# A change to a kernel

A Trainium2 kernel in raw Bass. Each change is traced through the code before it is run; then its result is given, and at the end why.

## The inputs

From the reference program:

~~~python
kernel_name = 'mk_adaln_attn_ffn_d2_seqx_r4_6bc801'
~~~

The reference program's inputs, by name, type and shape:

~~~text
x: float32 [2, 1024, 256]
itok_B_0_6: int32 [2]
itok_B_0_7: int32 [2]
itok_Sx32_0_1023: int32 [1024, 32]
condB_uprev: float32 [2]
itok_B_0_8: int32 [2]
mask_SxS_bk0: bool [1024, 1024]
mask_Sx32_bk1: bool [1024, 32]
L0_cond_down_w: float32 [8, 256, 128]
L0_cond_down_b: float32 [8, 128]
L0_cond_up_w: float32 [8, 128, 256]
L0_cond_up_b: float32 [8, 256]
L0_cond_ln_g: float32 [8, 256]
L0_cond_ln_b: float32 [8, 256]
L0_attn_key: float32 [4, 256, 256]
L0_attn_value: float32 [4, 256, 256]
L0_attn_time_maa_x: float32 [256]
L0_attn_time_maa_w: float32 [256]
L0_attn_time_maa_k: float32 [256]
L0_attn_time_maa_v: float32 [256]
L0_attn_time_maa_r: float32 [256]
L0_attn_time_maa_w1: float32 [256, 128]
L0_attn_time_maa_w2: float32 [4, 32, 256]
L0_attn_time_decay: float32 [256]
L0_attn_time_decay_w1: float32 [256, 64]
L0_attn_time_decay_w2: float32 [64, 256]
L0_attn_time_faaaa: float32 [4, 64]
L0_attn_W_r: float32 [256, 256]
L0_attn_W_k: float32 [256, 256]
L0_attn_W_v: float32 [256, 256]
L0_attn_W_o: float32 [256, 256]
L0_attn_ln_w: float32 [256]
L0_attn_ln_b: float32 [256]
L0_cond2_W1: float32 [256, 1024]
L0_cond2_b1: float32 [1024]
L0_cond2_W2: float32 [1024, 192]
L0_cond2_b2: float32 [192]
L0_cond2_We: float32 [8, 1024, 64]
L0_cond2_be: float32 [8, 64]
L0_ffn_Wg: float32 [256, 8]
L0_ffn_W1: float32 [8, 256, 1024]
L0_ffn_b1: float32 [8, 1024]
L0_ffn_W2: float32 [8, 1024, 256]
L0_ffn_b2: float32 [8, 256]
L1_cond_Wq: float32 [256, 256]
L1_cond_bq: float32 [256]
L1_cond_Wk: float32 [256, 256]
L1_cond_bk: float32 [256]
L1_cond_Wv: float32 [256, 256]
L1_cond_bv: float32 [256]
L1_cond_Wo: float32 [256, 256]
L1_cond_bo: float32 [256]
L1_attn_Wq: float32 [256, 16, 64]
L1_attn_Wk: float32 [256, 16, 64]
L1_attn_Wv: float32 [256, 16, 64]
L1_attn_Wo: float32 [16, 64, 256]
L1_cond2_W1: float32 [10, 256, 64]
L1_cond2_b1: float32 [10, 64]
L1_cond2_W2: float32 [10, 64, 256]
L1_cond2_b2: float32 [10, 256]
L1_cond2_gamma: float32 [10, 256]
L1_cond2_beta: float32 [10, 256]
L1_ffn_W_r: float32 [256, 256]
L1_ffn_W_k: float32 [256, 256]
L1_ffn_W_v: float32 [256, 256]
L1_ffn_mu_r: float32 [256]
L1_ffn_mu_k: float32 [256]
~~~

## The kernel

This version passes the check below. Parts that the changes do not touch are left out, as marked.

~~~python
from contextlib import ExitStack
import numpy as np
import concourse.bass as bass
from concourse import mybir
F32 = mybir.dt.float32
BF16 = mybir.dt.bfloat16
I32 = mybir.dt.int32
U32 = mybir.dt.uint32
U8 = mybir.dt.uint8
ALU = mybir.AluOpType
ACT = mybir.ActivationFunctionType
AX = mybir.AxisListType
P = 128
B = 2
S = 1024
D = 256
N = B * S
# ... lines 18 to 29 left out
    def wait_ge(self, sem, n):
        if self.had.get(sem, 0) < n:
            self.had[sem] = n
            self.eng.wait_ge(sem, n)
class Chain:
    def __init__(self, sem, w):
        self.sem, self.w, self.n = sem, w, 0
    def step(self, ins):
        ins.then_inc(self.sem, 1)
        self.n += 1
        return self.n
    def after(self, n):
        self.w.wait_ge(self.sem, n)
class Ring:
    def __init__(self, filled, by, banks=range(8)):
        self.sem, self.by, self.banks = filled, by, list(banks)
        self.order, self.at = [], {}
        self.n = {k: 0 for k in by}
    def plan(self, key, eng):
        self.n[eng] += 1
        self.at[key] = (len(self.order), eng, self.n[eng])
        self.order.append(key)
# ... lines 52 to 55 left out
    def emptied(self, key):
        _, eng, n = self.at[key]
        return self.by[eng], n
# ... lines 59 to 61 left out
    def into(self, key):
        return self.by[self.at[key][1]]
class Box:
    pass
def unread(e, K, i, n):
    even = K.ident.bitcast(BF16)
    for _ in range(n):
        e.matmul(K.PS[:, i, :].rearrange("p (a x) -> p a x", a=2), even[:, 0:P], even.unsqueeze(1).broadcast_to([P, 2, 256]), start=True, stop=True)
# ... lines 70 to 101 left out
def adapter(K, tag, k, n_ids, idx0, names, hT, ready, ready_x):
    a, PS, ring, X = K.a, K.PS, K.ring, K.X
# ... lines 104 to 118 left out
    def pool(e, w):
        for b in range(B):
# ... lines 121 to 123 left out
            for t in range(0, TB_, 2):
                e.tensor_tensor(s.xb[:, t:t + 2], X[:, TB_ * b + t:TB_ * b + t + 2, :], s.bub.unsqueeze(1).broadcast_to([P, 2, D]), ALU.add).then_inc(s_xb, 1)
# ... lines 126 to 167 left out
    def dve(e, w, own):
        for b in range(B):
# ... lines 170 to 188 left out
            for t in range(TB_):
                e.tensor_scalar(s.y[:, t, :], s.y[:, t, :], s.mv[:, t, 0:1], s.st[:, 80 + t:81 + t], ALU.subtract, ALU.mult).then_inc(s_norm, 1)
# ... lines 191 to 195 left out
    a, arena = K.a, K.arena
    s_xT, s_x = ([K.sem(f"{n}{b}") for b in range(B)] for n in ("xt", "x"))
    s_w, s_ids = K.sem("tmix_weights"), K.sem("ids")
    K.s_tmix_w = s_w
    K.w1 = arena.up(2 * P).rearrange("p (c n) -> p c n", c=2)
    K.w2 = arena.up(D)
    K.dw1 = arena.up(2 * 64).rearrange("p (c n) -> p c n", c=2)
    K.dw2 = arena.up(D)
    K.Wr, K.Wk, K.Wv, K.Wo = (arena.up(2 * D).rearrange("p (c n) -> p c n", c=2) for _ in range(4))
    K.hT2 = [arena.up(2 * S).rearrange("p (c s) -> p c s", c=2) for _ in range(B)]
    K.mark2 = arena.lo
# ... lines 207 to 211 left out
    K.ad_a = ad
# ... lines 213 to 247 left out
def phase_b(K):
    a, PS, ring, X, cv, arena, ident = K.a, K.PS, K.ring, K.X, K.cv, K.arena, K.ident
    arena.lo = K.mark2
# ... lines 251 to 280 left out
    K.W1c = arena.up(2 * FH).rearrange("p (c n) -> p c n", c=2)
    K.Wc = [flat(z).rearrange("p (f n) -> p f n", f=8) for z in K.hT2]
    K.bc = [arena.up(D), St[0].rearrange("p c n j -> p (c n j)")[:, 0:D]]
    K.Wg = arena.up(16).rearrange("p (c n) -> p c n", c=2)
    Wgb = arena.up(16).rearrange("p (c n) -> p c n", c=2)
    WcT = top0[:, 0:2 * FH].rearrange("p (c f) -> p c f", c=2)
    WcG = K.WcG = st[0][:, 418:490]
    bcT = st[0][:, 490:492]
    s_wt, s_wgb = K.sem("cond2_turned"), K.sem("cond2_gate_bias")
    K.s_cond2_w = s_wc = [K.sem(f"cond2_weights{b}") for b in range(B)]
    xT1 = K.xT1 = [rT[0], kT[0]]
    K.hbs = [top0[:, 4096 * j:4096 * j + 4096] for j in range(2)]
    hb = K.hb = [z.rearrange("p (f s) -> p f s", f=8) for z in K.hbs]
    C1 = K.C1_0 = vtok[0]
# ... lines 295 to 321 left out
        elif s[0] in ("d2", "k", "r"):
# ... lines 323 to 349 left out
        for key in groups[0]:
# ... lines 351 to 369 left out
    K.b_done = K.end = b_done
    def sp(e, w):
# ... lines 372 to 380 left out
        for b in range(B):
# ... lines 382 to 384 left out
            e.dma_start(K.Wc[b][:, :, 0:192], a["L0_cond2_W2"].rearrange("(f p) n -> p f n", f=8)).then_inc(s_wc[b], 16)
            e.dma_start(K.Wc[b][:, :, 192:256], a["L0_cond2_We"].rearrange("e (f p) n -> e p f n", f=8)[bass.ds(r, 1)].rearrange("e p f n -> (e p) f n")).then_inc(s_wc[b], 16)
# ... lines 387 to 389 left out
            e.dma_start(K.bc[b][:, 0:192], a["L0_cond2_b2"].partition_broadcast(P)).then_inc(s_wc[b], 16)
            e.dma_start(K.bc[b][:, 192:256], a["L0_cond2_be"][bass.ds(r, 1)].rearrange("e n -> (e n)").partition_broadcast(P)).then_inc(s_wc[b], 16)
    def pe(e, w):
        def group(key):
            w.wait_ge(*ring.free(key))
            return ring.bank(key)
# ... lines 396 to 415 left out
        def product(tag, b, f, wt):
            src = xf[f]
# ... lines 418 to 478 left out
        def states(b, c):
# ... lines 480 to 484 left out
            for n in range(7):
                for hh in range(2):
                    ch = P * c + 64 * hh
                    h = e.matmul(PS[rows(hh), i, 64 * n:64 * n + 64], kE[b][:, n, ch:ch + 64], vtok[b][:, n, ch:ch + 64], start=True, stop=True)
            h.then_inc(ring.sem, 1)
        def outputs(b, g):
# ... lines 491 to 502 left out
            for n, c, hh in todo:
                ch = P * c + 64 * hh
# ... lines 505 to 517 left out
        def result(b, g):
            for j in (2 * g, 2 * g + 1):
                i = group(("o", b, j))
                if b + j == 0:
                    unread(e, K, i, 4)
                w.wait_ge(*ring.emptied(("yn", b, 1, g)))
                for x in range(2):
                    t = 2 * j + x
                    for k in range(2):
                        h = e.matmul(PS[:, i, D * x:D * x + D], ynT[b][:, k, P * t:P * t + P], Wo[:, k, :], start=k == 0, stop=k == 1)
                h.then_inc(ring.sem, 1)
        def gate():
# ... lines 530 to 551 left out
        def condition(q, t):
            i = group(("co", q, t))
            for f in range(8):
                w.wait_ge(*ring.emptied(("ch", q, f)))
# ... lines 556 to 595 left out
    def act(e, w, own):
        def group(key):
            w.wait_ge(*ring.filled(key))
            return ring.bank(key)
        for name, b, *s in ORDER:
# ... lines 601 to 606 left out
            elif name in ("k", "r"):
# ... lines 608 to 610 left out
                for n, c in NC:
                    key = (name, b, c, n)
                    e.copy(dst[:, c, 512 * n:512 * n + 512], PS[:, group(key), :]).then_inc(ring.into(key), 1)
# ... lines 614 to 625 left out
            elif name == "v":
                for j in range(4):
                    key = ("v", b, j)
                    e.copy(vtok[b][:, 2 * j:2 * j + 2, :], PS[:, group(key), :].rearrange("p (a c) -> p a c", a=2)).then_inc(ring.into(key), 1)
            elif name == "L" and s[0] > 16:
                h, c = s
                for hh in range(2):
# ... lines 633 to 635 left out
                    if h == 64:
                        e.copy(block(b, c, hh)[0:64, :, 64:128], ps[0:64, :, 0, :]).then_inc(ring.into(key), 1)
                        continue
                    own.step(e.copy(block(b, c, hh)[0:32, :, 32:64], ps[0:32, :, 0, :]))
                    e.copy(block(b, c, hh)[64:96, :, 96:128], ps[64:96, :, 1, :]).then_inc(ring.into(key), 1)
            elif name == "kE":
                if not b:
                    e.activation(st[0][:, 416:417], ident[:, 0:1], ACT.Sqrt)
                for c, g in CN:
                    key = ("kE", b, c, g)
                    e.copy(kE[b][:, 4 * g:4 * g + 4, P * c:P * c + P], PS[:, group(key), :].rearrange("p (t x) -> p t x", t=4)).then_inc(ring.into(key), 1)
            elif name == "y":
                g, = s
                for hh in range(2):
# ... lines 650 to 652 left out
                    e.copy(ytok[b][:, 4 * g:4 * g + 4, :].rearrange("p n (c hh j) -> p n c hh j", c=2, hh=2)[:, :, :, hh, :], PS[:, group(key), :].rearrange("p (n c j) -> p n c j", n=4, c=2)).then_inc(ring.into(key), 1)
# ... lines 654 to 662 left out
            elif name == "h":
                q, f = s
                key = ("ch", q, f)
                e.activation(hb[q][:, f, :], PS[:, group(key), :], ACT.Gelu, bias=K.cvec[:, CB1 + f:CB1 + f + 1]).then_inc(ring.into(key), 1)
            elif name == "S" and b and s[0]:
                e.activation(st[1][:, 416:417], ident[:, 0:1], ACT.Sqrt)
    def dve(e, w, own):
        def group(key):
            w.wait_ge(*ring.filled(key))
            return ring.bank(key)
        def then(ins):
            own.after(own.step(ins))
        def mix(b):
# ... lines 676 to 681 left out
            e.tensor_tensor(xx[:, :, 1:S], hT[:, :, 0:S - 1], hT[:, :, 1:S], ALU.subtract).then_inc(s_bx, 1)
# ... lines 683 to 699 left out
        def grow(b, h, c):
# ... lines 701 to 706 left out
            e.tensor_tensor(up, up, Wh[:, :, 0:1].broadcast_to([P, S // (2 * h), h]), ALU.mult).then_inc(s_rE, 1)
# ... lines 708 to 727 left out
        def stats(b, g):
# ... lines 729 to 735 left out
            mean, var, t1, t2 = (z[:, o + 16 * g:o + 16 * g + 16] for o in (192, 256, 352, 384))
# ... lines 737 to 743 left out
        def scale(b, g):
# ... lines 745 to 749 left out
            e.tensor_tensor(yg, yg, z[:, 320 + 16 * g:336 + 16 * g].unsqueeze(2).broadcast_to([P, 16, 64]), ALU.mult).then_inc(s_yn, 1)
        for name, b, *s in ORDER:
# ... lines 752 to 757 left out
            elif name == "D":
# ... lines 759 to 761 left out
                for g in range(2):
                    for hh in range(2):
                        key = ("D", b, c, g, hh)
                        e.tensor_tensor(block(b, c, hh)[:, 4 * g:4 * g + 4, :], PS[:, group(key), :].rearrange("p (n t) -> p n t", n=4), ident.unsqueeze(1).broadcast_to([P, 4, P]), ALU.mult).then_inc(ring.into(key), 1)
            elif name == "L":
                h, c = s
                grow(b, h, c)
                if h <= 16:
                    li = LEVELS.index(h)
                    mask = K.lmask[:, 64 * li:64 * li + 64].rearrange("p (m j) -> p m j", j=h).unsqueeze(1)
                    for hh in range(2):
# ... lines 773 to 777 left out
                        out = block(b, c, hh).rearrange("p n (m two j) -> p n m two j", two=2, j=h)[:, :, :, 1, :]
                        ps = PS[:, group(key), :].rearrange("p (n m j) -> p n m j", n=8, j=h)
                        e.copy_predicated(out, mask.broadcast_to([P, 8, 64 // h, h]), ps).then_inc(ring.into(key), 1)
# ... lines 781 to 790 left out
            elif name == "G":
                e.tensor_copy(WcG, PS[:, group("G"), 0:72]).then_inc(ring.into("G"), 1)
# ... lines 793 to 797 left out
            elif name == "co":
                q, t = s
                key = ("co", q, t)
                w.wait_ge(s_wc[0], 80)
                e.tensor_tensor(C1[:, 4 * q + t, :], PS[:, group(key), 0:D], K.bc[0], ALU.add).then_inc(ring.into(key), 1)
    def pool(e, w, own):
# ... lines 804 to 806 left out
        for name, b, *s in ORDER:
# ... lines 808 to 820 left out
            elif name == "L":
# ... lines 822 to 828 left out
                Wh = Wl[b][h][:, c].rearrange("p (m two) -> p m two", two=2)
                w.wait_ge(*ring.filled(("L", b, h, c, 1)))
                e.tensor_tensor(low, low, Wh[:, :, 1:2].broadcast_to([P, S // (2 * h), h]), ALU.mult).then_inc(s_kF, 1)
    return sp, pe, act, dve, pool
def phase_d(K):
    a, PS, ring, X, cvec, arena, ident, kslot = K.a, K.PS, K.ring, K.X, K.cvec, K.arena, K.ident, K.kslot
    nc = K.nc
    W1c, Wc, bc, Wg = K.W1c, K.Wc, K.bc, K.Wg
    K.LB = LB = nc.dram_tensor("prior", (S, S), F32, kind="Internal").ap()
    LBt = LB.rearrange("q k -> (q k)").rearrange("(g s m p) -> g m s p", s=4, m=P, p=P)
    C1d = nc.dram_tensor("rows", (N, D), F32, kind="Internal").ap()
    Ye = nc.dram_tensor("ye", ((E - 1) * CAP, D), F32, kind="Internal").ap()
    Yl = nc.dram_tensor("yl", (CAP, D), F32, kind="Internal").ap()
    Ya = nc.dram_tensor("ya", (E * CAP, D), F32, kind="Internal").ap()
# ... lines 843 to 848 stand in the diff
    xr0, xr1 = (flat(z) for z in xT1)
    lbt, lbw = (z.rearrange("p f n -> p (f n)") for z in Wc)
    b2e = arena.span(m2, m2 + 2048).up(E * D)
    arena.lo = m2 + 8192
    CN = [z.bitcast(BF16).rearrange("p (g x) -> p g x", g=4) for z in (arena.up(1024), arena.span(K.hi0 - 1024, K.hi0).up(1024))]
    arena.lo = m2 + 9344
    late = arena.up(2048)
    gt = [late[:, D * j:D * j + D] for j in range(8)]
# ... lines 857 to 861 left out
    pkf, pkh, pkm_f = arena.up(256), arena.up(256), arena.up(256)
    pkl, pkt = arena.up(P).bitcast(BF16), arena.up(P).bitcast(BF16)
    oneT = [z.bitcast(BF16).rearrange("p (g x) -> p g x", x=32) for z in (pm, arena.up(2048))]
# ... lines 865 to 873 stand in the diff
        at[0] += n
        return rt[:, at[0] - n:at[0]]
    def v8(z):
        return z.rearrange("p (t e) -> p t e", e=8)
# ... lines 878 to 880 left out
    LG, V1, PQ = ra(144), ra(128), ra(256)
# ... lines 882 to 888 left out
    GI, IDX = kt(I32), ra(32).bitcast(I32)
# ... lines 890 to 892 left out
    oneP = [z.bitcast(BF16).rearrange("p (g x) -> p g x", x=P) for z in (late[:, 0:1024], late[:, 1024:2048], more)]
    xgT = [xr0[:, 1024 * j:1024 * j + 1024].rearrange("p (c s) -> p c s", c=2) for j in range(2)]
    ye = [xr1[:, 1024 * j:1024 * j + 1024].rearrange("p (t c) -> p t c", t=4) for j in range(2)]
    COUNTS = {q: range(3 * q - 3, min(3 * q, 16)) for q in range(1, 7)}
    FORMS = {3: 0, 4: 1, 5: 2, 7: 3}
    N_PRIOR = 4
# ... lines 899 to 905 stand in the diff
                ring.plan(("ch", q, f), "act")
# ... lines 907 to 917 stand in the diff
    EARLY = 3
    for q in range(E + 1):
        if q < E:
            for c in range(2):
                ring.plan(("xgT", q, c), "act")
            for f in range(8):
                if q == E - 1 and f == EARLY:
                    plan_out("eo", q - 1)
                ring.plan(("eh", q, f), "act")
            for g in COUNTS.get(q, ()):
                ring.plan(("count", g), "act")
# ... lines 929 to 935 stand in the diff
        K.sem("d_" + n) for n in ("top", "pexp", "oh", "lo", "hi", "hi_place", "hi_tile", "gi", "combine"))
    s_w1 = [K.sem(f"d_w1_{j}") for j in range(2)]
    s_w2 = [K.sem(f"d_w2_{j}") for j in range(2)]
# ... lines 939 to 941 left out
    K.s_lb, K.s_comb = s_lb, s_comb
    def experts_done(w):
        w.wait_ge(*ring.emptied(("eo", E - 1, 2)))
        w.wait_ge(*ring.emptied(("eh", E - 1, 7)))
        w.wait_ge(s_yl, 16)
        w.wait_ge(s_ye[0], 32 * E // 2)
        w.wait_ge(s_ye[1], 32 * (E // 2 - 1))
    def store_last(e, w):
        w.wait_ge(s_yl, 16)
        e.dma_start(Ya[CAP * (E - 1):CAP * E, :], Yl).then_inc(s_ye[(E - 1) % 2], 16)
    K.store_last = store_last
# ... lines 953 to 957 left out
    K.experts_done, K.combined, K.lb_done = experts_done, combined, lb_done
    K.d_last = [ring.emptied(("eo", E - 1, 2)), ring.emptied(("eh", E - 1, 7))]
# ... lines 960 to 962 left out
    K.end = d_end
    def sp(e, w):
# ... lines 965 to 971 left out
        def put(r):
            w.wait_ge(s_diff, r + 1)
            e.dma_start(LBt[4 * r:4 * r + 4].rearrange("g m s p -> m (g s) p"), lbt.rearrange("m (x p) -> m x p", p=P)).then_inc(s_lb, 16)
# ... lines 975 to 983 stand in the diff
            if q == 1:
                e.dma_start(b2e, a["L0_ffn_b2"].rearrange("e c -> (e c)").partition_broadcast(P)).then_inc(s_b2, 16)
                e.dma_start(pki, a["idxT"]).then_inc(s_pk, 16)
                e.dma_start(pkm, a["imaskT"]).then_inc(s_pk, 16)
        for q in range(E + 1):
# ... lines 989 to 991 left out
            if q:
                w.wait_ge(*ring.emptied(("eo", q - 1, 2)))
                y = ye[(q - 1) % 2]
                if q == E:
                    e.dma_start(Yl.rearrange("(t p) c -> p t c", p=P), y).then_inc(s_yl, 16)
# ... lines 997 to 1006 left out
    def pe(e, w):
        def group(key):
            w.wait_ge(*ring.free(key))
            return ring.bank(key)
        def turned(key, srcs):
            i = group(key)
            for j, src in enumerate(srcs):
                h = e.transpose(PS[:, i, P * j:P * j + P], src, ident)
            h.then_inc(ring.sem, 1)
        def hidden(tag, q, src, s0, wt, fs=range(8)):
            for f in fs:
                i = group((tag, q, f))
# ... lines 1019 to 1026 stand in the diff
                        w.wait_ge(*ring.emptied((tag[0] + "h", q, f)))
                        h = e.matmul(PS[:, i, D * j:D * j + D], src[:, f, P * (t + j):P * (t + j) + P], wt[:, f, :], start=f == 0, stop=f == 7)
                h.then_inc(ring.sem, 1)
        def logits(q):
            i = group(("logits", q))
            w.wait_ge(*ring.emptied(("cT", q, 1)))
            for t in range(4):
                s0 = 512 * (q % 2) + P * t
                for k in range(2):
# ... lines 1036 to 1046 stand in the diff
            for f in range(8):
                h = e.matmul(PS[:, i, 0:D], hb[1][:, f, P * t:P * t + P], Wc[1][:, f, :], start=f == 0, stop=f == 7)
            h.then_inc(ring.sem, 1)
        def places():
            i = group("places")
# ... lines 1052 to 1055 left out
            for t in range(16):
                h = e.matmul(at[:, :, t + 1:17, :], oneb, OH[:, :, t:t + 1, :].broadcast_to([P, 2, 16 - t, 8]), start=False, stop=t == 15)
            h.then_inc(ring.sem, 1)
        def slots():
            i = group("slots")
            w.wait_ge(s_hi_p, 1)
            w.wait_ge(s_hi_t, 1)
            for k in range(2):
                w.wait_ge(s_lo, k + 1)
                for t in range(NT):
                    h = e.matmul(PS[:, i, 0:64], lo1[:, k, t, :], hi2[:, 16 * k + t].rearrange("p two j -> p (two j)"), start=k + t == 0, stop=k + t == NT)
            h.then_inc(ring.sem, 1)
        def count(g):
# ... lines 1069 to 1071 left out
            for x in range(16):
                r = 32 * (x % 4)
                h = e.matmul(PS[r:r + 32, i, P * (x // 4):P * (x // 4) + P], oneT[g // 8][:, 16 * (g % 8) + x, :], oneP[g % 3][:, x, :], start=True, stop=True)
            h.then_inc(ring.sem, 1)
        w.wait_ge(K.s_cond2_w[1], 64)
        for name, q in COND:
            if name == "ch":
# ... lines 1079 to 1089 stand in the diff
            elif name == "gate":
                gate(q)
            elif name == "logits":
                logits(q)
            elif name == "places":
                places()
            else:
                slots()
# ... lines 1098 to 1104 stand in the diff
                w.wait_ge(s_w1[q % 2], 16 * (q // 2) + 16)
                w.wait_ge(*ring.emptied(("xgT", q, 1)))
                hidden("eh", q, xgT[q % 2], 0, exw[q % 2][0], range(EARLY if q == E - 1 else 8))
                for g in COUNTS.get(q, ()):
                    count(g)
            if q:
                w.wait_ge(s_w2[(q - 1) % 2], 16 * ((q - 1) // 2) + 16)
                result("eo", q - 1, hb[(q - 1) % 2], exw[(q - 1) % 2][1])
            if q == E - 1:
                hidden("eh", q, xgT[q % 2], 0, exw[q % 2][0], range(EARLY, 8))
    def act(e, w, own):
        def group(key):
            w.wait_ge(*ring.filled(key))
            return ring.bank(key)
        def logs(q):
            if q in FORMS:
                w.wait_ge(s_form, 2 * FORMS[q] + 2)
                e.activation(lbw, lbw, ACT.Ln).then_inc(s_log, 1)
        for q in range(2, 4):
# ... lines 1124 to 1129 stand in the diff
        e.activation(hi2[:, :, 0, :], hi1, ACT.Identity, scale=kslot[:, 8:9]).then_inc(s_hi_p, 1)
        for q in range(E):
            for c in range(2):
                key = ("xgT", q, c)
                e.copy(xgT[q % 2][:, c, :], PS[:, group(key), :]).then_inc(ring.into(key), 1)
            if q == E - 1:
                logs(q)
            for f in range(8):
                key, o = ("eh", q, f), CB1 + 8 + 8 * q + f
                e.activation(hb[q % 2][:, f, :], PS[:, group(key), :], ACT.Gelu_apprx_tanh, bias=cvec[:, o:o + 1]).then_inc(ring.into(key), 1)
            for g in COUNTS.get(q, ()):
# ... lines 1141 to 1143 left out
                e.copy(CN[g // 4 % 2][:, g % 4, :], PS[:, group(key), :]).then_inc(ring.into(key), 1)
            if q < E - 1:
                logs(q)
    def dve(e, w, own):
        def group(key):
            w.wait_ge(*ring.filled(key))
            return ring.bank(key)
        def then(ins):
            own.after(own.step(ins))
        def ones():
            w.wait_ge(s_pk, 32)
            own.step(e.tensor_copy(pkm_f, pkm))
            then(e.tensor_scalar(pkf, pki, 1.0, None, ALU.add))
            then(e.tensor_scalar(pkh, pkf, float(P + 1), None, ALU.is_ge))
            for k in range(2, TB_):
# ... lines 1159 to 1165 stand in the diff
        def nth(g):
            if g >= 3:
                w.wait_ge(*ring.filled(("count", g - 3)))
            e.tensor_tensor(oneP[g % 3], io1.unsqueeze(1).broadcast_to([P, 16, P]), pkl[:, 16 * g:16 * g + 16].unsqueeze(2).broadcast_to([P, 16, P]), ALU.is_equal).then_inc(s_oneP, 1)
# ... lines 1170 to 1176 left out
        def differ(r):
            w.wait_ge(s_log, r + 1)
            e.tensor_tensor(lbt, lbt, lbw, ALU.subtract).then_inc(s_diff, 1)
        def result(tag, q, bias, dst, ts=(0, 2)):
            for t in ts:
                key = (tag, q, t)
                e.tensor_tensor(dst[:, t:t + 2, :], PS[:, group(key), :].rearrange("p (a c) -> p a c", a=2), bias.unsqueeze(1).broadcast_to([P, 2, D]), ALU.add).then_inc(ring.into(key), 1)
        def select(t0, t1):
            n, c0, c1 = t1 - t0, 8 * t0, 8 * t1
            lg, v1, m2 = v8(LG[:, c0:c1]), v8(V1[:, c0:c1]), LG[:, 128 + t0:128 + t1]
            rev = kslot[:, 0:8].unsqueeze(1).broadcast_to([P, n, 8])
            def by8(z):
                return z.unsqueeze(2).broadcast_to([P, n, 8])
            then(e.tensor_reduce(mx[:, t0:t1], lg, AX.X, ALU.max))
            then(e.tensor_tensor(lg, lg, by8(mx[:, t0:t1]), ALU.subtract))
            then(e.scalar_tensor_tensor(out=v1, in0=lg, scalar=0.0, in1=rev, op0=ALU.is_equal, op1=ALU.mult))
            then(e.tensor_reduce(IV[:, 0, t0:t1], v1, AX.X, ALU.max))
            e.tensor_tensor(OHv[:, 0, t0:t1], rev, by8(IV[:, 0, t0:t1]), ALU.is_equal).then_inc(s_oh, 1)
            w.wait_ge(s_oh, t0 // 4 + 1)
            then(e.scalar_tensor_tensor(out=v1, in0=OHv[:, 0, t0:t1], scalar=-1e30, in1=lg, op0=ALU.mult, op1=ALU.add))
            e.tensor_reduce(m2, v1, AX.X, ALU.max).then_inc(s_top, 1)
            w.wait_ge(s_top, t0 // 8 + 1)
            then(e.tensor_tensor(v1, v1, by8(m2), ALU.is_equal))
            then(e.tensor_tensor(v1, v1, rev, ALU.mult))
            then(e.tensor_reduce(IV[:, 1, t0:t1], v1, AX.X, ALU.max))
            e.tensor_tensor(OHv[:, 1, t0:t1], rev, by8(IV[:, 1, t0:t1]), ALU.is_equal).then_inc(s_oh, 1)
        def result3(t):
            key = ("co", 3, t)
            e.tensor_tensor(C1[1][:, 4 + t, :], PS[:, group(key), 0:D], bc[1], ALU.add).then_inc(ring.into(key), 1)
        w.wait_ge(K.s_cond2_w[1], 64)
        for name, q in COND:
            if name == "cT":
# ... lines 1209 to 1227 stand in the diff
        then(e.tensor_scalar(cm, at[:, 0, 16, :], float(CAP), None, ALU.min))
        then(e.tensor_tensor(PQv[:, 1], at[:, 1, 0:16, :], cm.unsqueeze(1).broadcast_to([P, 16, 8]), ALU.add))
        w.wait_ge(s_oh, 4)
        own.step(e.tensor_tensor(PQv[:, 1], PQv[:, 1], OHv[:, 1], ALU.mult))
        own.step(e.tensor_tensor(PQv[:, 0], at[:, 0, 0:16, :], OHv[:, 0], ALU.mult))
        own.after(own.n)
        e.tensor_reduce(pos1, PQv, AX.X, ALU.add).then_inc(ring.into("places"), 1)
        w.wait_ge(*ring.emptied("places"))
# ... lines 1236 to 1238 left out
        n_sl = own.step(e.scalar_tensor_tensor(out=lo_, in0=h_, scalar=-float(P), in1=pos1, op0=ALU.mult, op1=ALU.add))
        own.step(e.tensor_scalar(keep, pos1, float(CAP), 1000.0, ALU.is_gt, ALU.mult))
        then(e.scalar_tensor_tensor(out=h_, in0=IV, scalar=-4.0, in1=h_, op0=ALU.mult, op1=ALU.add))
        then(e.tensor_tensor(hx, h_, keep, ALU.add))
        w.wait_ge(s_bits, 3)
        hk = hx.rearrange("p k t -> p (k t)").unsqueeze(2).broadcast_to([P, 32, 32])
        e.tensor_tensor(hi1, ioh.unsqueeze(1).broadcast_to([P, 32, 32]), hk, ALU.is_equal).then_inc(s_hi, 1)
# ... lines 1246 to 1253 stand in the diff
        then(e.scalar_tensor_tensor(out=mx, in0=zs, scalar=1e-9, in1=mx, op0=ALU.mult, op1=ALU.add))
        then(e.reciprocal(wk[:, 0, :], mx))
        own.step(e.tensor_tensor(wk[:, 1, :], wk[:, 0, :], EX[:, 128:144], ALU.mult))
        then(e.tensor_scalar(keep, pos1, float(CAP), None, ALU.is_le))
        n_wk = own.step(e.tensor_tensor(WK, wk, keep, ALU.mult))
        i = group("slots")
        own.after(n_wk)
        e.tensor_copy(PQ[:, 0:32], PS[:, i, 0:32]).then_inc(s_gi, 1)
        w.wait_ge(s_gi, 1)
        e.tensor_tensor(IDX, PS[:, i, 32:64], PQ[:, 0:32], ALU.add).then_inc(ring.into("slots"), 1)
        then(e.scalar_tensor_tensor(out=sl, in0=h_, scalar=float(P), in1=lo_, op0=ALU.mult, op1=ALU.add))
        then(e.scalar_tensor_tensor(out=sl, in0=sl, scalar=float(E * CAP - 1), in1=keep, op0=ALU.add, op1=ALU.mult))
        own.step(e.tensor_scalar(is7[:, :, 0:TB_], IV[:, :, 0:TB_], 1.0, None, ALU.is_equal))
        then(e.memset(is7[:, :, TB_:NT], 0.0))
        own.step(e.tensor_tensor(of7, WK, is7, ALU.mult))
        own.step(e.tensor_tensor(is7, sl, is7, ALU.mult))
        own.after(own.n)
        own.step(e.tensor_tensor(W7, of7[:, 0, :], of7[:, 1, :], ALU.add))
        own.step(e.tensor_tensor(WE, WK, of7, ALU.subtract))
        own.step(e.tensor_tensor(G7f, is7[:, 0, :], is7[:, 1, :], ALU.add))
        then(e.tensor_tensor(sl, sl, is7, ALU.subtract))
# ... lines 1275 to 1281 stand in the diff
            if q:
                if q > 2:
                    w.wait_ge(s_ye[(q - 1) % 2], 32 * ((q - 1) // 2))
                w.wait_ge(s_b2, 16)
                for t in (0, 2):
                    result("eo", q - 1, b2e[:, D * (q - 1):D * q], ye[(q - 1) % 2], (t,))
# ... lines 1288 to 1306 left out
    def fetch_rows(e, w, m):
        t, k = ROWS[m]
        if m >= 8:
            w.wait_ge(s_comb, m - 7)
        src, at_ = (Yl, G7[:, t:t + 1]) if k is None else (Ya if t >= TB_ else Ye, GI[:, k, t:t + 1])
        e.indirect_dma_start(gt[m % 8], None, src[:, :], bass.IndirectOffsetOnAxis(ap=at_.bitcast(U32), axis=0)).then_inc(s_g[m % 8], 16)
# ... lines 1313 to 1318 stand in the diff
        e.tensor_copy(trib, K.triu).then_inc(s_bits, 1)
        w.wait_ge(s_io, 16)
        e.tensor_copy(io1, iota[:, 0:P]).then_inc(s_bits, 1)
        e.tensor_copy(ioh, iota[:, P:160]).then_inc(s_bits, 1)
# ... lines 1323 to 1329 stand in the diff
                w.wait_ge(*ring.filled(("xgT", q - 2, 1)))
            for t in range(4):
                e.indirect_dma_start(xg[q % 2][:, t, :], None, C1d[:, :], bass.IndirectOffsetOnAxis(ap=IDX[:, 4 * q + t:4 * q + t + 1].bitcast(U32), axis=0)).then_inc(s_xg[q % 2], 16)
# ... lines 1333 to 1336 left out
        for m, (t, k) in enumerate(ROWS):
            if k is None:
                w.wait_ge(s_yl, 16)
# ... lines 1340 to 1343 left out
def phase_e(K):
    a, PS, X, cv, arena, ident, nc = K.a, K.PS, K.X, K.cv, K.arena, K.ident, K.nc
    LB, PM = K.LB, K.PM
    arena.lo, arena.hi = K.e_mark, K.hi0
    FP = [nc.dram_tensor(f"parts{k}", (3, D, S), BF16, kind="Internal").ap() for k in range(4)]
# ... lines 1349 to 1364 left out
    K.f_band, K.f_space, K.f_load = arena.up(896), flat(K6[0]).bitcast(F32)[:, 2 * S:8 * S], None
    K.f_low = arena.lo - 896
    K.scored = lambda w, z: w.wait_ge(s_sc, z + 1)
    K.X4T = X4T = [arena.down(2 * S).rearrange("p (c s) -> p c s", c=2) for _ in range(2)]
# ... lines 1369 to 1377 left out
    ring = Ring(K.sem("e_filled"), {"act": K.sem("e_emptied_act"), "dve": K.sem("e_emptied_dve")}, [4, 5])
# ... lines 1379 to 1397 left out
    for s in PREP:
        pring.plan(s, "act" if s[0] == "T" else "dve")
# ... lines 1400 to 1428 left out
    K.e_done = K.end = e_done
    def sp(e, w):
        def store(o, c):
            w.wait_ge(s_lo, max(CHUNK[("P", o, c, n)] for n in range(2)) + 1)
            for part, src in ((0, HM[o % 2][:, 0, c]), (1, HM[o % 2][:, 1, c]), (2, LO[o % 2][:, c])):
                e.dma_start(FP[o][part][P * c:P * c + P, :], src).then_inc(s_fp[o][c], 16)
# ... lines 1435 to 1484 left out
    def pe(e, w):
        def group(key, ring=ring):
            w.wait_ge(*ring.free(key))
            return ring.bank(key)
        def prep(s):
# ... lines 1490 to 1497 left out
            elif s[0] == "P":
# ... lines 1499 to 1507 left out
                wt = Wk4 if kind == "k" else Wq4
# ... lines 1509 to 1580 left out
    def act(e, w, own):
        def group(key, ring=ring):
            w.wait_ge(*ring.filled(key))
            return ring.bank(key)
# ... lines 1585 to 1590 left out
        def middle(s):
            _, o, c, n = s
            w.wait_ge(*pring.emptied(s))
            e.copy(HM[o % 2][:, 1, c, 512 * n:512 * n + 512], R1[o % 2][:, c, 512 * n:512 * n + 512]).then_inc(s_mid, 1)
        def prep():
# ... lines 1596 to 1600 left out
            for s in PREP:
                if s[0] == "T":
                    e.copy(xT4[s[1]][:, s[2] % 2, 512 * (s[2] // 2):512 * (s[2] // 2) + 512], PS[:, group(s, pring), :]).then_inc(pring.into(s), 1)
# ... lines 1604 to 1608 left out
        def turn(z):
            w.wait_ge(s_val, (z - 8) // 4 + 1)
            for g in range(2):
                if turned_by(z, g) == "act":
                    key, r = ("t", z, g), (ring, ring1)[g]
                    e.copy(Pt[z % 8][:, 512 * g:512 * g + 512], PS[:, group(key, r), :]).then_inc(r.into(key), 1)
# ... lines 1615 to 1617 left out
        def values(z, ks):
# ... lines 1619 to 1624 left out
            e.copy(OT[:, P * g:P * g + P], PS[:, OBK, P * g:P * g + P]).then_inc(s_ot, 1)
        def close(b, k):
            key = ("c", b, k)
            i = group(key)
            if k < 4:
                e.copy(Ots[b][:, k % 2, 512 * (k // 2):512 * (k // 2) + 512], PS[:, i, :]).then_inc(ring.into(key), 1)
# ... lines 1631 to 1645 left out
    def dve(e, w, own):
        def group(key, ring=ring):
            w.wait_ge(*ring.filled(key))
            return ring.bank(key)
        def rest(s):
# ... lines 1651 to 1655 left out
            e.scalar_tensor_tensor(out=R1[o % 2][:, c, 512 * n:512 * n + 512], in0=PS[:, group(s, pring), :], scalar=bias,
                                   in1=HM[o % 2][:, 0, c, 512 * n:512 * n + 512], op0=ALU.add, op1=ALU.subtract).then_inc(pring.into(s), 1)
        def low(s):
            _, o, c, n = s
            w.wait_ge(s_mid, CHUNK[s] + 1)
            e.tensor_tensor(LO[o % 2][:, c, 512 * n:512 * n + 512], R1[o % 2][:, c, 512 * n:512 * n + 512], HM[o % 2][:, 1, c, 512 * n:512 * n + 512], ALU.subtract).then_inc(s_lo, 1)
        def prep():
            last = None
            for s in PREP:
# ... lines 1665 to 1669 left out
                if s[0] == "V":
                    _, b, k = s
                    e.tensor_tensor(V4[b][:, 2 * k:2 * k + 2, :, 0:16], PS[:, group(s, pring), :].rearrange("p (a h j) -> p a h j", a=2, h=16),
                                    bvb.rearrange("p (h j) -> p h j", h=16).unsqueeze(1).broadcast_to([P, 2, 16, 16]), ALU.add).then_inc(pring.into(s), 1)
# ... lines 1674 to 1694 left out
        def normal(m):
# ... lines 1696 to 1702 left out
            e.tensor_tensor(Oc[:, m % TB_, :].rearrange("p (h j) -> p h j", h=16), ov[:, :, 0:16], rc.unsqueeze(2).broadcast_to([P, 16, 16]), ALU.mult).then_inc(ring.into(key), 1)
# ... lines 1704 to 1713 left out
        def then(ins):
            own.after(own.step(ins))
# ... lines 1716 to 1737 left out
def phase_f(K):
    a, PS, X, arena, ident, X4T = K.a, K.PS, K.X, K.arena, K.ident, K.X4T
    arena.lo = K.base0
# ... lines 1741 to 1746 left out
    K.f_y0 = arena.lo
# ... lines 1748 to 1759 left out
    ring = Ring(K.sem("f_filled"), {"act": K.sem("f_emptied_act"), "dve": K.sem("f_emptied_dve")}, [7])
# ... lines 1761 to 1789 left out
        for key in between(z):
# ... lines 1791 to 1793 left out
    K.f_steps = K.end = f_steps
    K.o0_done = lambda w: w.wait_ge(*ring.emptied(("o", 7)))
    K.g_biased = None
# ... lines 1797 to 1804 left out
    K.f_load = load
# ... lines 1806 to 1808 left out
    def pe(e, w):
        def chunk(u, c):
# ... lines 1811 to 1815 left out
            if c < 4:
                wt, n = (Wk5, Wq5)[c // 2], c % 2
# ... lines 1818 to 1924 left out
    K.f_project = last
# ... lines 1926 to 1953 left out
    def act(e, w, own):
# ... lines 1955 to 1963 left out
        def turn(z):
            w.wait_ge(s_tf, 2 * z + 1)
            w.wait_ge(s_val, z - 1)
            e.copy(Pt[2 * z % 4], PS[:, 4, 0:384]).then_inc(s_tc[0], 1)
# ... lines 1968 to 2074 left out
def phase_g(K):
    a, PS, ring, X, cv, cvec, arena, ident = K.a, K.PS, K.ring, K.X, K.cv, K.cvec, K.arena, K.ident
# ... lines 2077 to 2129 left out
    K.end = g_end
# ... lines 2131 to 2144 left out
    def pe(e, w):
        K.f_steps(w)
        for s in ORDER:
# ... lines 2148 to 2178 left out
            else:
                t = s[2]
                src, wt = (ws[b].xr, Wr7) if s[0] == "r" else (ws[b].ka, Wv7)
# ... lines 2182 to 2212 left out
    def dve(e, w, own):
# ... lines 2214 to 2218 left out
        def adapted(b):
# ... lines 2220 to 2239 left out
            for t in range(TB_):
                e.tensor_scalar(q.y[:, t, :], q.y[:, t, :], q.mv[:, t, 0:1], q.st[:, 80 + t:81 + t], ALU.subtract, ALU.mult).then_inc(s_norm, 1)
# ... lines 2242 to 2278 left out
    def biased(e, w, b, t):
# ... lines 2280 to 2282 left out
        e.tensor_tensor(q.xb[:, t:t + 2], X[:, TB_ * b + t:TB_ * b + t + 2, :], q.bub.unsqueeze(1).broadcast_to([P, 2, D]), ALU.add).then_inc(s_xb, 1)
    K.g_biased = biased
# ... lines 2285 to 2299 left out
        K = Box()
        K.a, K.out, K.nc = a, out, nc
        words = 52600
        K.arena = arena = Arena(ctx.enter_context(nc.sbuf_tensor("arena", [P, words], F32)), words)
        K.PS = ctx.enter_context(nc.psum_tensor("PS", [P, 8, 512], F32))
        K.sem = lambda name: ctx.enter_context(nc.semaphore("s_" + name))
        K.ring = Ring(K.sem("filled"), {"act": K.sem("emptied_act"), "dve": K.sem("emptied_dve")})
        K.s_const, K.s_ones = K.sem("const"), K.sem("ones")
        K.ident, K.triu, K.onesm = (arena.up(P) for _ in range(3))
        K.lmask = arena.up(80).bitcast(U8)
        K.cvec = arena.up(NCV)
        K.X = arena.up(NT * D).rearrange("p (t c) -> p t c", t=NT)
        K.kslot = arena.up(42)[:, 0:41]
        K.ids = arena.up(8).bitcast(I32)
        K.base0, K.hi0 = arena.lo, arena.hi
        K.cv = lambda name, c: K.cvec[:, CIDX[name] + c:CIDX[name] + c + 1]
# ... lines 2316 to 2424 left out
~~~

## The check

Each version is built for the chip and then run in the instruction-level simulator with its race detector on. The run must end, and the outputs must be finite and agree with the reference within bounds. A version can fail by a data race, a semaphore race, a deadlock, NaN or inf, wrong values, a read of memory that it has not written, or a refusal by the build. The simulator fills memory that was never written with NaN and refuses most reads of bytes that still belong to an earlier tile. The race detector takes semaphore waits and drains, with what follows from them, as order. Queue order serves between TensorE's matmuls and transposes, except in the row-tile case below; on another engine it does not order a compute instruction's write after an earlier compute instruction's read, whatever the distance. It also counts as data races, when nothing orders them, two engines on one PSUM bank and 32-partition quadrant, reads included; two matmuls from different row tiles of one tiling mode into one bank and quadrant; and two Pool instructions in which different Q7 cores both read or both write the same 16 partitions, the cores being counted from each operand's start partition. A wait on an engine's compute instruction covers its earlier compute instructions. Most reads of SBUF or PSUM bytes last written under another tensor's name are refused, padding included.

## Change 1, to the kernel above

~~~diff
--- before.py
+++ after.py
@@ -843,6 +843,8 @@
     m2 = K.mark2
     arena.lo, arena.hi = K.base0, K.hi0
     pm = arena.up(2 * S)
+    Wgate, pick = pm[:, 0:256].rearrange("p (f n) -> p f n", f=8), pm[:, 256:264]
+    parts = [pm[:, 264 + 512 * j:776 + 512 * j] for j in range(2)]
     K.PM = PM = pm.bitcast(U8).rearrange("p (t k) -> p t k", t=TB_)
     K.e_mark = arena.lo
     xT1, hb, hbs = K.xT1, K.hb, K.hbs
@@ -865,9 +867,9 @@
     C1 = [z.rearrange("p (t c) -> p t c", t=TB_) for z in (K.C1_0.rearrange("p t c -> p (t c)"), arena.up(TB_ * D))]
     exs = [arena.up(4096) for _ in range(2)]
     exw = [(z[:, 0:2048].rearrange("p (c n) -> p c n", c=2), z[:, 2048:4096].rearrange("p (f n) -> p f n", f=8)) for z in exs]
-    lo1 = hbs[0][:, 0:2048].bitcast(BF16).rearrange("p (k t j) -> p k t j", k=2, t=16)
-    hi1 = hbs[0][:, 2048:2560].bitcast(BF16).rearrange("p (x j) -> p x j", x=32)
-    hi2 = hbs[0][:, 2560:3584].bitcast(BF16).rearrange("p (x two j) -> p x two j", x=32, two=2)
+    lo1 = oneT[1].rearrange("p g x -> p (g x)").rearrange("p (k t j) -> p k t j", k=2, t=16)
+    hi1 = late[:, 0:512].bitcast(BF16).rearrange("p (x j) -> p x j", x=32)
+    hi2 = late[:, 512:1536].bitcast(BF16).rearrange("p (x two j) -> p x two j", x=32, two=2)
     rt = arena.up(1400)
     at = [0]
     def ra(n):
@@ -899,7 +901,8 @@
     def plan_out(tag, q):
         for t in (0, 2):
             ring.plan((tag, q, t), "dve")
-    COND = [("ch", 2), ("cT", 0), ("cT", 1), ("ch", 3), ("logits", 0), ("logits", 1), ("co", 2), ("co3", 0), ("cT", 2), ("gate", 3), ("logits", 2), ("co3", 1), ("places", 0), ("co3", 2), ("co3", 3), ("slots", 0)]
+    COND = [("ch", 2), ("cT", 0), ("cT", 1), ("gate", 2), ("logits", 0), ("logits", 1), ("ch", 3), ("sums", 2), ("gate", 3), ("sums", 3)]
+    COND += [("co2", 0), ("places", 0), ("co2", 2), ("co3", 0), ("slots", 0), ("co3", 1), ("co3", 2), ("co3", 3)]
     for name, q in COND:
         if name == "ch":
             for f in range(8):
@@ -907,11 +910,11 @@
         elif name == "cT":
             for c in range(2):
                 ring.plan(("cT", q, c), "dve")
-        elif name == "co":
-            plan_out("co", q)
-        elif name == "co3":
-            ring.plan(("co", 3, q), "dve")
-        elif name in ("logits", "gate"):
+        elif name in ("co2", "co3"):
+            ring.plan(("co", int(name[2]), q), "dve")
+        elif name == "gate":
+            ring.plan(("gate", q), "act")
+        elif name in ("logits", "sums"):
             ring.plan(("logits", q), "dve")
         else:
             ring.plan(name, "dve")
@@ -929,7 +932,7 @@
         if q and q != E - 1:
             plan_out("eo", q - 1)
     ROWS = [(t, k) for t in range(TB_) for k in range(2)] + [(t, None) for t in range(TB_)] + [(t, k) for t in range(TB_, NT) for k in range(2)]
-    s_yl = K.sem("d_last")
+    s_yl, s_gate = K.sem("d_last"), K.sem("d_gate")
     s_b2, s_io, s_pk, s_c1, s_bits, s_oneT, s_oneP, s_form, s_log, s_diff, s_lb, s_pm = (
         K.sem("d_" + n) for n in ("b2", "iota", "pk", "rows", "bits", "onet", "onep", "form", "log", "diff", "lb", "pmask"))
     s_top, s_pexp, s_oh, s_lo, s_hi, s_hi_p, s_hi_t, s_gi, s_comb = (
@@ -975,9 +978,14 @@
         e.dma_start(iota, a["k_iota"]).then_inc(s_io, 16)
         get_w(0, 0)
         get_w(0, 1)
+        def put_rows(q, t0, t1):
+            e.dma_start(C1d[512 * q + P * t0:512 * q + P * t1, :].rearrange("(t p) c -> p t c", p=P), C1[q // 2][:, 4 * (q % 2) + t0:4 * (q % 2) + t1, :]).then_inc(s_c1, 16)
         for q in range(4):
+            if q == 3:
+                w.wait_ge(*ring.emptied(("co", 3, 1)))
+                put_rows(3, 0, 2)
             w.wait_ge(*ring.emptied(("co", q, 2 if q == 2 else 3)))
-            e.dma_start(C1d[512 * q:512 * q + 512, :].rearrange("(t p) c -> p t c", p=P), C1[q // 2][:, 4 * (q % 2):4 * (q % 2) + 4, :]).then_inc(s_c1, 16)
+            put_rows(q, 2 * (q // 3), 4)
             if q == 0:
                 get_w(1, 0)
                 get_w(1, 1)
@@ -1019,8 +1027,8 @@
                 for k in range(2):
                     h = e.matmul(PS[:, i, :], wt[:, k, P * f:P * f + P], src[:, k, s0:s0 + 512], start=k == 0, stop=k == 1)
                 h.then_inc(ring.sem, 1)
-        def result(tag, q, src, wt):
-            for t in (0, 2):
+        def result(tag, q, src, wt, ts=(0, 2)):
+            for t in ts:
                 i = group((tag, q, t))
                 for j in range(2):
                     for f in range(8):
@@ -1036,11 +1044,22 @@
                     h = e.matmul(PS[:, i, 8 * t:8 * t + 8], xT1[q // 2][:, k, s0:s0 + P], Wg[:, k, :], start=k == 0, stop=k == 1)
             h.then_inc(ring.sem, 1)
         def gate(q):
+            i = group(("gate", q))
+            if q == 3:
+                unread(e, K, i, 2)
+            w.wait_ge(s_gate, 1)
+            for f in range(8):
+                w.wait_ge(*ring.emptied(("ch", q, f)))
+                r = 32 * (f % 4)
+                h = e.matmul(PS[r:r + 32, i, :], Wgate[:, f, :], hb[q % 2][:, f, :], start=f < 4, stop=f >= 4)
+            h.then_inc(ring.sem, 1)
+        def sums(q):
             i = group(("logits", q))
+            if q == 3:
+                unread(e, K, i, 4)
+            w.wait_ge(*ring.emptied(("gate", q)))
             for t in range(4):
-                for f in range(8):
-                    w.wait_ge(*ring.emptied(("ch", q, f)))
-                    h = e.matmul(PS[:, i, 8 * t:8 * t + 8], hb[q % 2][:, f, P * t:P * t + P], K.WcG[:, 8 * f:8 * f + 8], start=f == 0, stop=f == 7)
+                h = e.matmul(PS[:, i, 8 * t:8 * t + 8], parts[q % 2][:, P * t:P * t + P], pick, start=True, stop=True)
             h.then_inc(ring.sem, 1)
         def result3(t):
             i = group(("co", 3, t))
@@ -1079,11 +1098,13 @@
                 w.wait_ge(*ring.emptied(("xT1", 1, q % 2, 1)))
                 hidden("ch", q, xT1[1], 512 * (q % 2), W1c)
             elif name == "cT":
-                w.wait_ge(*ring.emptied(("co", q, 2 if q == 2 else 3)))
+                w.wait_ge(*ring.emptied(("co", q, 3)))
                 for c in range(2):
                     turned(("cT", q, c), [C1[q // 2][:, 4 * (q % 2) + j, P * c:P * c + P] for j in range(4)])
-            elif name == "co":
-                result("co", q, hb[q % 2], Wc[1])
+            elif name == "co2":
+                result("co", 2, hb[0], Wc[1], (q,))
+            elif name == "sums":
+                sums(q)
             elif name == "co3":
                 w.wait_ge(*ring.emptied(("ch", 3, 7)))
                 result3(q)
@@ -1098,7 +1119,7 @@
         for q in range(E + 1):
             if q < E:
                 if q == 0:
-                    unread(e, K, group(("xgT", 0, 0)), 28)
+                    unread(e, K, group(("xgT", 0, 0)), 36)
                 w.wait_ge(s_xg[q % 2], 64 * (q // 2) + 64)
                 for c in range(2):
                     turned(("xgT", q, c), [xg[q % 2][:, j, P * c:P * c + P] for j in range(4)])
@@ -1124,6 +1145,7 @@
             for f in range(8):
                 key = ("ch", q, f)
                 e.activation(hb[q % 2][:, f, :], PS[:, group(key), :], ACT.Gelu, bias=cvec[:, CB1 + f:CB1 + f + 1]).then_inc(ring.into(key), 1)
+            e.copy(parts[q % 2], PS[:, group(("gate", q)), :]).then_inc(ring.into(("gate", q)), 1)
         w.wait_ge(s_top, 2)
         e.activation(EX, LG, ACT.Exp).then_inc(s_pexp, 1)
         w.wait_ge(s_hi, 1)
@@ -1159,7 +1181,9 @@
                 then(e.scalar_tensor_tensor(out=pkh, in0=pkf, scalar=float(P * k + 1), in1=pkh, op0=ALU.is_ge, op1=ALU.add))
             then(e.scalar_tensor_tensor(out=pkl, in0=pkh, scalar=-float(P), in1=pkf, op0=ALU.mult, op1=ALU.add))
             then(e.scalar_tensor_tensor(out=pkh, in0=pkh, scalar=kslot[:, 24:25], in1=pkm_f, op0=ALU.add, op1=ALU.mult))
-            then(e.tensor_scalar(pkt, pkh, 1000.0, None, ALU.subtract))
+            own.step(e.tensor_scalar(pkt, pkh, 1000.0, None, ALU.subtract))
+        def tiles():
+            own.after(own.n)
             for x in range(4):
                 z = slice(64 * (x % 2), 64 * (x % 2) + 64)
                 e.tensor_tensor(oneT[x // 2][:, z, :], io1[:, 0:32].unsqueeze(1).broadcast_to([P, 64, 32]), pkt[:, 64 * x:64 * x + 64].unsqueeze(2).broadcast_to([P, 64, 32]), ALU.is_equal).then_inc(s_oneT, 1)
@@ -1209,19 +1233,20 @@
                 for c in range(2):
                     key, s0 = ("cT", q, c), 512 * (q % 2)
                     e.tensor_copy(xT1[q // 2][:, c, s0:s0 + 512], PS[:, group(key), :]).then_inc(ring.into(key), 1)
-            elif name == "co":
-                result("co", q, bc[1], C1[1][:, 0:4, :])
-            elif name == "co3" and q < 2:
-                result3(q)
-            elif name == "gate":
-                key = ("logits", q)
-                e.tensor_tensor(v8(LG[:, 32 * q:32 * q + 32]), v8(PS[:, group(key), 0:32]), K.WcG[:, 64:72].unsqueeze(1).broadcast_to([P, 4, 8]), ALU.add).then_inc(ring.into(key), 1)
+            elif name == "co2" and q == 0:
+                result("co", 2, bc[1], C1[1][:, 0:4, :], (0,))
             elif name == "logits":
                 key = ("logits", q)
                 e.tensor_copy(LG[:, 32 * q:32 * q + 32], PS[:, group(key), 0:32]).then_inc(ring.into(key), 1)
                 if q:
                     w.wait_ge(*ring.emptied(key))
-                    select(4 * q - 4 if q == 1 else 8, 8 * q)
+                    select(0, 8)
+            elif name == "sums":
+                key = ("logits", q)
+                e.tensor_tensor(v8(LG[:, 32 * q:32 * q + 32]), v8(PS[:, group(key), 0:32]), K.WcG[:, 64:72].unsqueeze(1).broadcast_to([P, 4, 8]), ALU.add).then_inc(ring.into(key), 1)
+                if q == 3:
+                    w.wait_ge(*ring.emptied(key))
+                    select(8, 16)
         i = group("places")
         at = PS[:, i, 0:272].rearrange("p (k t e) -> p k t e", k=2, t=17)
         PQv = PQ.rearrange("p (k t e) -> p k t e", k=2, t=16)
@@ -1246,8 +1271,8 @@
         for k in range(2):
             e.tensor_tensor(lo1[:, k], io1.unsqueeze(1).broadcast_to([P, 16, P]), lo_[:, k, :].unsqueeze(2).broadcast_to([P, 16, P]), ALU.is_equal).then_inc(s_lo, 1)
             if k == 0:
-                for t in (2, 3):
-                    result3(t)
+                result("co", 2, bc[1], C1[1][:, 0:4, :], (2,))
+        result3(0)
         w.wait_ge(s_pexp, 1)
         own.step(e.tensor_reduce(zs, v8(EX[:, 0:128]), AX.X, ALU.add))
         then(e.tensor_scalar(mx, EX[:, 128:144], 1.0, None, ALU.add))
@@ -1275,7 +1300,11 @@
         then(e.tensor_scalar(G7f, G7f, -float((E - 1) * CAP), 0.0, ALU.add, ALU.max))
         e.tensor_copy(GI, sl).then_inc(s_gi, 1)
         e.tensor_copy(G7, G7f).then_inc(s_gi, 1)
+        result3(1)
         ones()
+        result3(2)
+        result3(3)
+        tiles()
         for q in range(E + 1):
             if q in FORMS:
                 form(FORMS[q])
@@ -1313,6 +1342,13 @@
     K.add_rows, K.ROWS = add_rows, ROWS
     def pool(e, w, own):
         K.b_done(w)
+        own.step(e.memset(pm[:, 0:256], 0.0))
+        own.step(e.tensor_tensor(pick, ident[:, 0:8], ident[:, 32:40], ALU.add))
+        own.after(own.n)
+        own.step(e.tensor_tensor(pick, pick, ident[:, 64:72], ALU.add))
+        own.step(e.tensor_copy(Wgate[:, :, 0:8], K.WcG[:, 0:64].rearrange("p (f n) -> p f n", f=8)))
+        own.after(own.n)
+        e.tensor_tensor(pick, pick, ident[:, 96:104], ALU.add).then_inc(s_gate, 1)
         w.wait_ge(K.s_ones, 1)
         e.tensor_copy(oneb, K.onesm)
         e.memset(OH[:, :, 16, :], 0.0)
@@ -1323,7 +1359,7 @@
         t128 = kslot[:, 25:41].unsqueeze(1).unsqueeze(3).broadcast_to([P, 2, 16, 32])
         w.wait_ge(s_hi, 1)
         e.tensor_tensor(hi2[:, :, 1, :].rearrange("p (k t) j -> p k t j", k=2), hi1.rearrange("p (k t) j -> p k t j", k=2), t128, ALU.mult).then_inc(s_hi_t, 1)
-        w.wait_ge(s_c1, 64)
+        w.wait_ge(s_c1, 80)
         w.wait_ge(*ring.emptied("slots"))
         for q in range(E):
             if q >= 2:
~~~

### Trace

1. Hunks in order.
   - `Wgate`, `pick` and `parts` are carved from `pm`: words 0:256, 256:264, 264:776 and 776:1288 of 2048.
   - `lo1` moves to `oneT[1]`; `hi1` and `hi2` move to `late[:, 0:512]` and `late[:, 512:1536]`.
   - `COND` is reordered. The plan gains `("gate", q)` for act; `("logits", 2)` and `("logits", 3)` come from `sums`.
   - `s_gate` is added.
   - SP stores rows in five DMAs instead of four.
   - PE `result` takes `ts`, `gate` becomes four column groups, `sums` is new, the dispatch follows, and the filler goes from 28 to 36.
   - ACT copies gate banks into `parts`.
   - DVE splits `ones`/`tiles`, and `co2`/`co3` consumption moves.
   - Pool builds `Wgate` and `pick`; its row wait is 80.

2. Ring order, positions from zero: ch2 0-7, cT 8-11, gate2 12, logits0 13, logits1 14, ch3 15-22, logits2 23, gate3 24, logits3 25, co2-0 26, places 27, co2-2 28, co3-0 29, slots 30, co3-1 31, co3-2 32, co3-3 33. The old list also has 34 entries (8+4+8+2+2+1+2+1+1+1+1+2+1), so `xgT` starts at the same bank.

3. Does each consumer follow the plan? ACT runs ch2, the gate2 copy, ch3, the gate3 copy, which is planned order. DVE runs cT0, cT1, logits0, logits1, sums2, sums3, then `result("co", 2, ..., (0,))`, places, co2-2 inside `if k == 0`, `result3(0)`, slots, `result3(1)`, `result3(2)`, `result3(3)`. That is the planned dve order, so the counts from `into` and `emptied` match.

4. Can it deadlock? PE at slots needs `s_lo` of 2. DVE raises it after consuming co2-2, and PE issues position 28 before 30. The other slots waits are `s_hi_p` from ACT and `s_hi_t` from Pool. ACT needs `s_top` of 2, raised in `select(8, 16)` before DVE touches places, then `s_hi`. Bank reuse goes eight back: co2-2 needs position 20 (ch3, act), slots needs 22, co3-1 needs 23 (sums2), xgT0-0 needs 26. ch3 f=5 at 20 needs gate2 at 12, which ACT copies before entering ch3. No cycle appears.

5. `select` counts. `select(0, 8)` raises `s_oh` to 1, waits 1, raises to 2; `s_top` goes to 1 and is waited at 1. `select(8, 16)` raises to 3, waits 8//4+1 = 3, then reaches 4; `s_top` is 2. The later `w.wait_ge(s_oh, 4)` is met.

6. Is the gate matmul right? The stationary operand `Wgate[:, f, :]` is 128x32, the moving `hb` slice 128x512, the output 32 partitions x 512 fp32, one full bank. At f=0..3 `start` is true, one in each quadrant. The PSUM page of the Trainium skill says the clear covers the bank only on quadrants written, so f=1 leaves quadrant 0's bits alone. f=4 returns to r=0 and adds; f=7 adds to r=96. All operands span 128 contraction rows, so there is one row tile, and different column tiles in one bank are allowed.

7. Is the sum right? `pick` has ones at rows j, 32+j, 64+j and 96+j of column j, so `parts.T @ pick` adds the four quadrants for expert j. The columns of `Wgate` past 8 are zeroed, so the remaining rows are finite zeros. Four groups with `start=True, stop=True` at disjoint columns accumulate nothing, so the clears are harmless. DVE adds the bias `WcG[:, 64:72]`, as chunk 3 did. Chunk 2 now uses the folded weights; `Wc[1]` serves both chunks, so only rounding differs.

8. Pool preparation. `memset` of `pm[:, 0:256]`, then `own.after(own.n)` before `tensor_copy(Wgate[:, :, 0:8])`. `pick` is added to three times with an `own.after` before the second and third. The last carries `s_gate`, and it sits behind the wait on the Wgate copy. PE waits `s_gate` 1 before reading. All start at partition 0, so no Q7 core crosses over.

9. What was in those `pm` words? `base0` held `w1` and `w2`, then `dw1`, `dw2`, `Wr` in phase b, if nothing precedes them. Pool writes after `K.b_done(w)`, whose body is left out. ACT's `parts` write follows a gate matmul that follows every phase-b PE read. `WcG` was written by DVE at "G" in phase b; that `b_done` covers it cannot be read here.

10. Next user of `pm`: `oneT[0]`, written by `tiles()`. DVE had waited on sums3 filled before `select(8, 16)`, and PE's gate and sums reads precede that. Closed for `parts`, `pick` and `Wgate`.

11. `lo1` in `oneT[1]`: 4096 bf16, which equals 2x16x128. PE reads it in slots; DVE takes `group("slots")` before `tiles()`. `hi1`/`hi2` in `late` span 1536 of 2048 words, and `oneP` is rewritten by `nth` only after the slots wait. Why move them: `hb[0]` must now outlive places, since `result("co", 2, hb[0], Wc[1], (2,))` is position 28; `hbs[0]` is next written by ACT at eh0, after PE has passed it. Whether `pki`, `pkm` or `iota` share `late` is in left-out lines. For `iota`, `w.wait_ge(s_bits, 3)` precedes `hi1` in any case.

12. `parts[q % 2]`: chunk 2 uses 0 and chunk 3 uses 1, each once, so there is no reuse. PE waits `ring.emptied(("gate", q))` before reading.

13. `unread` in `gate(3)` and `sums(3)` writes only the bank obtained by `group`, and the real starts overwrite all that is read. The same holds for the 36.

14. Rows. q=0, 1, 2 store four tiles each (`2 * (q // 3)` is 0). q=3 waits ("co", 3, 1) and stores tiles 0-1, then waits ("co", 3, 3) and stores 2-3. That is five DMAs, 80, and Pool waits for all of them; no partial value is used. The q=2 wait on t=2 follows t=0 on the same engine.

15. `ones` ends with `own.step` for `pkt`; `tiles` opens with `own.after(own.n)`, and `result3` does not step `own`. So `pkt` and `pkl` are finished. SP sends `pki` after chunk 1, independent of the later results.

16. The removed cT2 fed only `logits(2)`, now absent. `PS` reads of `at` end at the places reduce as before. `WcG` is no longer a PE operand.

17. Weighing: no printed line gives a race, cycle or wrong value. The riskiest new access is Pool's early write to `pm` and its read of `WcG`, which rests on `K.b_done(w)`; second is `late` holding `hi1`/`hi2`, released by `group("slots")`. The residual risk lies in left-out aliases and routing rounding. The forecast is a pass.

Verdict before the run: it passes the check (chance of passing: 82 in 100).

### Result

The version passed the check. It also gave the right result on a Trainium2 chip.

## Why change 1 passed

A near version failed with a data race:

~~~text
RaceCondition: Single-core race (core 0)
WRITE(arena) without proper synchronization with prior op READ(arena) which is PE instruction #1315, but this WRITE is only synchronized with PE instructions through #1310.
Prior Instruction I-2232 :  PE Matmult out=[dt.float32@PS_set+2560:[[4096, 128], [1, 256]]] in=[dt.float32@arena_set+10726:[[52600, 128], [1, 256]], dt.float32@arena_set+45064:[[52600, 128], [1, 128]]] start_tensor_calc=False stop_tensor_calc=False tile_size=(128, 128) tile_position=(0, 0) 
[cut]
~~~

From that version to this one:

~~~diff
--- before.py
+++ after.py
@@ -868,7 +868,7 @@
     exs = [arena.up(4096) for _ in range(2)]
     exw = [(z[:, 0:2048].rearrange("p (c n) -> p c n", c=2), z[:, 2048:4096].rearrange("p (f n) -> p f n", f=8)) for z in exs]
-    lo1 = hbs[0][:, 0:2048].bitcast(BF16).rearrange("p (k t j) -> p k t j", k=2, t=16)
-    hi1 = hbs[0][:, 2048:2560].bitcast(BF16).rearrange("p (x j) -> p x j", x=32)
-    hi2 = hbs[0][:, 2560:3584].bitcast(BF16).rearrange("p (x two j) -> p x two j", x=32, two=2)
+    lo1 = oneT[1].rearrange("p g x -> p (g x)").rearrange("p (k t j) -> p k t j", k=2, t=16)
+    hi1 = late[:, 0:512].bitcast(BF16).rearrange("p (x j) -> p x j", x=32)
+    hi2 = late[:, 512:1536].bitcast(BF16).rearrange("p (x two j) -> p x two j", x=32, two=2)
     rt = arena.up(1400)
     at = [0]
~~~

The change delays the second part of chunk 2's output. `COND` puts `("co2", 2)` after `("places", 0)`, so PE still reads `hb[0]` while DVE works on the places result. DVE's wait on places covers PE only through that group. The write of `hi1` follows before any wait on co2-2.

`hi1 = late[:, 0:512]...`, `hi2` in `late[:, 512:1536]` and `lo1` in `oneT[1]` keep those writes out of `hb[0]`. The near version differs only there, with all three in `hbs[0]`.

Its message names a PE matmul with a 256-column moving operand, a 128-column stationary operand, and both start and stop false. That fits `result("co", 2, hb[0], Wc[1], ...)` at a middle `f`. Likely #1310 ends places and #1315 is co2-2 with j=0, f=4. It then reads words 2304:2432 of `hbs[0]`, inside the old `hi1` range 2048:2560. The writer is cut from the message, so DVE's `hi1` write is likely.

The rule comes from the message and the stated check: a write must be synchronised with an earlier read on another engine. The new storage is released before reuse: `group("slots")` on DVE precedes `tiles()` and `nth`, and slots follows `s_hi_p`, `s_hi_t` and `s_lo`.

The trace in hindsight. The forecast was right. Step 11 decided it: it says `hb[0]` "must now outlive places" and names this as the reason for the move. Step 2's positions recount correctly: co2-0 at 26, places at 27, co2-2 at 28, slots at 30, 34 entries in all.

Step 17 ranked Pool's early `pm` write first, but the near run shows that the scratch placement was the weak point. Step 9 rested on the left-out body of `K.b_done` and on a guess about what lay at `base0`; step 11 left open whether `pki` or `pkm` share `late`. The pass shows no such conflict in the simulator. The chip result was also right.

To carry over. When a reorder makes one engine read a buffer later, check every scratch view aliased onto it, and whether each writer's last wait covers that later read or only an earlier group.
